# A change to a kernel

A Trainium2 kernel in Tile for eight cores. Each change is traced through the code before it is run; then its result is given, and at the end why.

## The inputs

From the reference program:

~~~python
kernel_name = 'mk_macaron_d2_jaxref_r8_66591e'
~~~

The reference program's inputs, by name, type and shape, before any split over the cores:

~~~text
L0_attn_x: bfloat16 [2, 1024, 128]
L0_attn_Wq: bfloat16 [1024, 128]
L0_attn_Wk: bfloat16 [1024, 128]
L0_attn_Wv: bfloat16 [1024, 128]
L0_attn_Wo: bfloat16 [128, 1024]
L0_ffn_weight: bfloat16 [128, 128]
L0_ffn_bias: bfloat16 [128]
L0_ffn_delta_w: bfloat16 [128, 4]
L0_ffn_delta_act: bfloat16 [1]
L1_attn_W_qkv: bfloat16 [128, 384]
L1_attn_b_qkv: bfloat16 [384]
L1_attn_W_proj: bfloat16 [128, 128]
L1_attn_b_proj: bfloat16 [128]
L1_ffn_gate_w: bfloat16 [16, 128]
L1_ffn_Wg: bfloat16 [16, 512, 128]
L1_ffn_Wu: bfloat16 [16, 512, 128]
L1_ffn_Wd: bfloat16 [16, 128, 512]
L1_ffn_Sg: bfloat16 [256, 128]
L1_ffn_Su: bfloat16 [256, 128]
L1_ffn_Sd: bfloat16 [128, 256]
~~~

## The kernel

This version passes the check below. Parts that the changes do not touch are left out, as marked.

~~~python
import math
import ml_dtypes
import numpy as np
import concourse.bass as bass
from concourse import mybir
ALU = mybir.AluOpType
ACT = mybir.ActivationFunctionType
AX = mybir.AxisListType
F32 = mybir.dt.float32
BF16 = mybir.dt.bfloat16
F16 = mybir.dt.float16
F32R = mybir.dt.float32r
I32 = mybir.dt.int32
LN2 = math.log(2.0)
CORES = [list(range(8))]
SHIFTS = [25, 20, 15, 10, 5]
def input_shard_spec():
    c8 = ("core_a", "core_b", "hbm")
    return {
        "L0_attn_x": (None, c8, None),
        "L0_attn_Wq": (c8, None),
        "L0_attn_Wk": (c8, None),
        "L0_attn_Wv": (c8, None),
        "L0_attn_Wo": (None, c8),
        "L1_ffn_Wg": (c8, None, None),
        "L1_ffn_Wu": (c8, None, None),
        "L1_ffn_Wd": (c8, None, None),
    }
def _bf(a):
    return np.asarray(a, np.float32).astype(ml_dtypes.bfloat16)
def _split3(v):
    v = np.asarray(v, np.float64)
    out = []
    for _ in range(3):
        p = np.asarray(v).astype(np.float16).astype(np.float64)
        out.append(p)
        v = v - p
    return out
BF_COLS = {}
F_COLS = {}
def _pack(parts, cols):
    off = 0
    mats = []
    for name, m in parts:
        full = np.zeros((128, m.shape[1]), np.float64)
        full[: m.shape[0]] = m
        cols[name] = (off, m.shape[0], m.shape[1])
        off += m.shape[1]
        mats.append(full)
    return np.concatenate(mats, 1)
def _tables():
    k = np.arange(128)
    ident = np.eye(128)
    tri = (k[None, :] >= k[:, None]).astype(float)
    strict = (k[:, None] < k[None, :]).astype(float)
# ... lines 56 to 65 left out
    blk1 = (thr[:, None] // 64 == np.arange(2)[None]).astype(float)
    blk2 = ((thr[:, None] // 32 == np.arange(4)[None]) & (thr[:, None] % 32 < 8)).astype(float)
    tri65 = np.concatenate([prefix.astype(float), np.ones((1, 64))], 0)
    iota = np.tile(np.arange(256)[None], (128, 1))
    e_of, thr_of, ch_of = k // 64, (k % 64) // 2, k % 2
    rows = np.arange(96) % 32
# ... lines 72 to 78 left out
    bf = _pack(
        [
            ("ident", ident),
            ("tri", tri),
            ("strict", strict),
            ("negi", -1024.0 * ident),
# ... lines 85 to 118 left out
    qc = np.zeros((8, 128, 1024))
# ... lines 120 to 137 left out
class Kern:
    def __init__(self, tc, ins, outs):
        self.tc, self.nc, self.ins, self.outs = tc, tc.nc, ins, outs
    def bf(self, name):
        o, r, w = BF_COLS[name]
        return self.cbf[0:r, o : o + w]
    def f(self, name):
        o, r, w = F_COLS[name]
        return self.cf[0:r, o : o + w]
    def gather(self, dst, src):
        with self.tc.collective(replica_groups=CORES, shared_outs=[dst[:]], sems=1) as cc:
            (recv,) = cc.sems
            cc.remote_dma_broadcast_einops(dst[:], src[:], remote_sem=recv, repeat="R p f -> S p R f")
            cc.wait_inc(recv, 16, acquire=[dst[:]])
    def alltoall(self, dst, src):
        with self.tc.collective(replica_groups=CORES, shared_outs=[dst[:]], sems=1) as cc:
            (recv,) = cc.sems
            cc.remote_dma_broadcast_einops(dst[:], src[:], remote_sem=recv, rearrange="R p S f -> S p R f")
            cc.wait_inc(recv, 16, acquire=[dst[:]])
    def setup(self):
        nc, C, ins = self.nc, self.C, self.ins
        self.x = self.W.tile([128, 2, 128], F32, name="x0", tag="x0", bufs=1)
        self.xin = C.tile([128, 2, 128], BF16, name="xin")
        nc.sync.dma_start(out=self.xin[:], in_=ins["L0_attn_x"][:, :, :].rearrange("t p d -> p t d"))
        small = C.tile([128, 8], BF16, name="small")
# ... lines 163 to 165 left out
        self.wq0 = C.tile([128, 128], BF16, name="wq0")
        nc.sync.dma_start(out=self.wq0[:], in_=ins["L0_ffn_weight"][:, :])
        self.cf = C.tile([128, self.tb_f.shape[1]], F32, name="cf")
        self.cbf = C.tile([128, self.tb_bf.shape[1]], BF16, name="cbf")
        nc.sync.dma_start(out=self.cf[:, 0:162], in_=self.tb_f[:, 0:162])
        nc.sync.dma_start(out=self.cbf[:], in_=self.tb_bf[:, :])
        self.bias0 = C.tile([1, 128], BF16, name="bias0")
        nc.scalar.dma_start(out=self.bias0[:], in_=ins["L0_ffn_bias"][None, :])
        nc.vector.tensor_copy(out=self.x[:], in_=self.xin[:])
        self.id16 = C.tile([128, 128], F16, name="id16")
        nc.vector.tensor_copy(out=self.id16[:], in_=self.bf("ident"))
        self.rawa = C.tile([128, 4, 128], BF16, name="rawa")
        for i, w in enumerate(("Wq", "Wk", "Wv", "Wo")):
            nc.sync.dma_start(out=self.rawa[:, i, :], in_=ins["L0_attn_" + w][:, :])
    def setup_late(self):
        nc, C, ins = self.nc, self.C, self.ins
        raw = self.W.tile([128, 16, 2, 256], BF16, name="rawm", tag="sel", bufs=1)
# ... lines 183 to 188 left out
        raws = C.tile([128, 3, 2, 128], BF16, name="raws")
# ... lines 190 to 192 left out
        rawg = C.tile([16, 128], BF16, name="rawg")
# ... lines 194 to 197 left out
        self.ints = C.tile([128, self.tb_i.shape[1]], I32, name="ints")
        nc.sync.dma_start(out=self.ints[:], in_=self.tb_i[:, :])
        pid = nc.sync.partition_id()
        self.al = C.tile([128, 2304], F16, name="al")
# ... lines 202 to 204 left out
        self.wpad = C.tile([128, 2, 2, 32], BF16, name="wpad")
        nc.gpsimd.memset(self.wpad[:], 0.0)
        self.bcol = C.tile([128, 2], BF16, name="bcol")
# ... lines 208 to 216 left out
        self.wv2 = C.tile([128, 16], BF16, name="wv2")
        nc.sync.dma_start(out=self.wv2[:], in_=wqkv[:, bass.ds(pid * 16 + 256, 16)])
        self.bv2 = C.tile([128, 16], BF16, name="bv2")
        nc.sync.dma_start(out=self.bv2[:], in_=bqkv[bass.ds(pid * 16 + 256, 16)][None, :].to_broadcast([128, 16]))
        self.wproj = C.tile([128, 128], BF16, name="wproj")
        nc.sync.dma_start(out=self.wproj[:], in_=ins["L1_attn_W_proj"][:, :])
        self.bproj = C.tile([1, 128], BF16, name="bproj")
        nc.sync.dma_start(out=self.bproj[:], in_=ins["L1_attn_b_proj"][None, :])
    def prep_moe_weights(self):
        nc, C = self.nc, self.C
        ident = self.bf("ident")
        self.wT = C.tile([128, 2, 3, 512], BF16, name="wT")
        for e in range(2):
            for i in range(3):
                ps = self.P.tile([128, 4, 128], BF16, name="pst", tag="t")
                for t in range(4):
                    nc.tensor.transpose(ps[:, t, :], self.raw[:, e, i, t, :], ident)
                nc.vector.tensor_copy(out=self.wT[:, e, i, :], in_=ps[:].rearrange("p a b -> p (a b)"))
        self.sT = C.tile([128, 3, 2, 128], BF16, name="sT")
        for i in range(3):
            ps = self.P.tile([128, 2, 128], BF16, name="pst2", tag="t")
            for t in range(2):
                nc.tensor.transpose(ps[:, t, :], self.raws[:, i, t, :], ident)
            nc.vector.tensor_copy(out=self.sT[:, i], in_=ps[:])
        self.gT = C.tile([128, 16], BF16, name="gT")
        ps = self.P.tile([128, 16], BF16, name="pst3", tag="t")
        nc.tensor.transpose(ps[:], self.rawg[:], ident[0:16, 0:16])
        nc.vector.tensor_copy(out=self.gT[:], in_=ps[:])
    def layernorm(self, x, out):
        nc, W = self.nc, self.W
        nt = x.shape[1]
        st = W.tile([128, nt, 6], F32, name="st", tag=f"st{nt}", bufs=2)
        mv = W.tile([128, nt, 2], F32, name="mv", tag=f"mv{nt}", bufs=2)
# ... lines 250 to 252 left out
        rs = W.tile([128, 2, nt], F32, name="rs", tag=f"rs{nt}", bufs=2)
# ... lines 254 to 260 left out
    def transpose_split(self, xn, dst, t):
        nc = self.nc
        ps = self.P.tile([128, 128], F32, name="psts", tag="t")
        nc.tensor.transpose(ps[:], xn, self.f("identf"))
        nc.scalar.copy(out=dst[:, 0, t, :], in_=ps[:])
        nc.vector.tensor_tensor(out=dst[:, 1, t, :], in0=ps[:], in1=dst[:, 0, t, :], op=ALU.subtract)
    def quant(self, x, nb, out, inv_mul, scale_mul, tag):
        nc, W = self.nc, self.W
        def t(shape, dt, n):
            return W.tile(shape, dt, name=tag + n, tag="q" + n + str(nb), bufs=2)
# ... lines 271 to 278 left out
        nc.vector.reciprocal(out=inv[:], in_=p2[:])
        def mul(o, a, m):
            if isinstance(m, float) or m.shape[1] == 1:
                nc.vector.tensor_scalar(out=o, in0=a, scalar1=m, scalar2=None, op0=ALU.mult)
            else:
                nc.vector.tensor_tensor(out=o, in0=a, in1=m, op=ALU.mult)
        mul(inv[:], inv[:], inv_mul)
        sc = t([128, nb], F32, "sc")
# ... lines 287 to 299 left out
    def prep_qffn(self):
        nc, C = self.nc, self.C
        th = C.tile([128, 5], F32, name="th")
        nc.scalar.activation(out=th[:], in_=self.small[:, 0:5], func=ACT.Tanh, scale=4.0)
        dp = C.tile([128, 5], F32, name="dp")
        nc.scalar.activation(out=dp[:], in_=th[:], func=ACT.Exp, scale=0.5 * LN2)
        dm = C.tile([128, 5], F32, name="dm")
# ... lines 307 to 309 left out
        ws = C.tile([128, 5], F32, name="ws")
# ... lines 311 to 313 left out
        wf = C.tile([128, 4, 32], F32, name="wf")
        nc.vector.tensor_copy(out=wf[:].rearrange("p a b -> p (a b)"), in_=self.wq0[:])
        wq = C.tile([128, 4, 32], F32, name="wqq")
        self.quant(wf[:], 4, wq[:], dm[:, 0:4], ws[:, 0:4], "w")
        ps = self.P.tile([128, 128], F32, name="pswq", tag="t")
        nc.tensor.transpose(ps[:], wq[:].rearrange("p a b -> p (a b)"), self.f("identf"))
        self.wqT = C.tile([128, 2, 128], BF16, name="wqT")
        nc.vector.tensor_copy(out=self.wqT[:, 0, :], in_=ps[:])
        nc.vector.tensor_tensor(out=self.wqT[:, 1, :], in0=ps[:], in1=self.wqT[:, 0, :], op=ALU.subtract)
        self.hbias = C.tile([1, 128], BF16, name="hbias")
        nc.vector.tensor_scalar(out=self.hbias[:], in0=self.bias0[:], scalar1=0.5, scalar2=None, op0=ALU.mult)
    def qffn(self, x, out):
        nc, W = self.nc, self.W
        nt = x.shape[1]
        nb = 4 * nt
        xn = W.tile([128, nt, 128], F32, name="xnq", tag=f"xnq{nt}", bufs=2)
        self.layernorm(x, xn)
        y = W.tile([128, nt, 128], BF16, name="yq", tag=f"yq{nt}", bufs=2)
        self.quant(
            xn[:].rearrange("p t (b i) -> p (t b) i", i=32), nb, y[:].rearrange("p t (b i) -> p (t b) i", i=32),
            self.ainv, 0.25, "a",
        )
        ps = self.P.tile([128, nt, 128], BF16, name="pstr", tag="t")
        for t in range(nt):
            nc.tensor.transpose(ps[:, t, :], y[:, t, :], self.bf("ident"))
        yT = W.tile([128, nt, 128], BF16, name="yT", tag=f"yT{nt}", bufs=2)
        nc.scalar.copy(out=yT[:], in_=ps[:])
        ps = self.P.tile([128, nt, 128], F32, name="psf", tag="t")
        for t in range(nt):
            for i in range(2):
                nc.tensor.matmul(ps[:, t, :], yT[:, t, :], self.wqT[:, i, :], start=(i == 0), stop=False)
            nc.tensor.matmul(ps[:, t, :], self.bf("ones")[0:1, :], self.hbias[:], start=False, stop=True)
        nc.vector.tensor_tensor(out=out, in0=ps[:], in1=x, op=ALU.add)
    def prep_attn1(self):
        nc, C = self.nc, self.C
        ps = self.P.tile([128, 3, 128], BF16, name="psw", tag="t")
        for i in range(3):
            nc.tensor.transpose(ps[:, i, :], self.rawa[:, i, :], self.bf("ident"))
        self.waT = C.tile([128, 3, 128], BF16, name="waT")
        nc.vector.tensor_copy(out=self.waT[:], in_=ps[:])
        self.wo = C.tile([65, 2, 129], BF16, name="wo")
        nc.gpsimd.memset(self.wo[:], 0.0)
        nc.gpsimd.memset(self.wo[64:65, :, 128:129], 1.0)
        ps = self.P.tile([64, 2, 128], BF16, name="pswo", tag="t")
        for h in range(2):
            nc.tensor.transpose(ps[:, h, :], self.rawa[:, 3, 64 * h : 64 * h + 64], self.bf("ident"))
        nc.vector.tensor_copy(out=self.wo[0:64, :, 0:128], in_=ps[:])
        self.v1 = C.tile([128, 16, 2, 65], F32R, name="v1")
# ... lines 362 to 364 left out
    def attn1_qkv(self, x):
        nc, W, P = self.nc, self.W, self.P
        xn = W.tile([128, 2, 128], F32, name="xna", tag="xna", bufs=1)
        self.layernorm(x, xn)
        xT = W.tile([128, 2, 2, 128], F16, name="xTa", tag="xTa", bufs=1)
        for t in range(2):
            self.transpose_split(xn[:, t, :], xT, t)
        allT = W.tile([128, 8, 512], F16, name="allT", tag="allT", bufs=1)
        self.gather(allT, xT[:].rearrange("p h t d -> p (h t d)"))
        self.at = allT[:].rearrange("p r (h t d) -> p r h t d", h=2, t=2)
        qk = W.tile([128, 2, 2048], F32, name="qk1", tag="big", bufs=1)
        return qk[:, 0, :], qk[:, 1, :]
    def attn1_proj(self, b, qT, kT):
        nc, P, at = self.nc, self.P, self.at
        for c in range(2):
            ps = P.tile([128, 2, 512], F32, name="psqk", tag="mm")
            for i in (1, 0):
                for hl in range(2):
                    nc.tensor.matmul(
                        ps[:, i, :], self.waT[:, i, :], at[:, 4 * c : 4 * c + 4, hl, b, :],
                        start=(hl == 0), stop=(hl == 1),
                    )
            lo = 1024 * b + 512 * c
            if b == 0:
                nc.scalar.copy(out=kT[:, lo : lo + 512], in_=ps[:, 1])
            else:
                nc.vector.tensor_copy(out=kT[:, lo : lo + 512], in_=ps[:, 1])
            nc.vector.tensor_copy(out=qT[:, lo : lo + 512], in_=ps[:, 0])
            ps = P.tile([128, 4, 2, 64], F32, name="psv", tag="t")
            for t in range(4):
                for hl in range(2):
                    nc.tensor.matmul(
                        ps[:, t].rearrange("p a b -> p (a b)"), at[:, 4 * c + t, hl, b, :], self.waT[:, 2, :],
                        start=(hl == 0), stop=(hl == 1),
                    )
            dst = self.v1[:, 8 * b + 4 * c : 8 * b + 4 * c + 4, :, 0:64]
            if b == 0:
                nc.scalar.copy(out=dst, in_=ps[:])
            else:
                nc.vector.tensor_copy(out=dst, in_=ps[:])
    def attn1_finish(self, send, x, out):
        nc, W = self.nc, self.W
        recv = W.tile([128, 8, 128], F32, name="recv", tag="arecv", bufs=2)
        self.alltoall(recv, send)
        sm = W.tile([128, 128], F32, name="asum", tag="asum", bufs=2)
        nc.vector.tensor_reduce(out=sm[:], in_=recv[:].rearrange("p r d -> p d r"), axis=AX.X, op=ALU.add)
        nc.vector.tensor_tensor(out=out[:, 0, :], in0=sm[:], in1=x[:, 0, :], op=ALU.add)
    def attn1_units(self, b, qc, qT, kT):
        nc, W, P = self.nc, self.W, self.P
        q0 = 512 * qc
        units = [[(kb, q0, 512, 0)] for kb in range(4 * qc)]
        d = 4 * qc
        units += [
            [(d, q0, 512, 0)],
            [(d + 1, q0 + 128, 384, 0), (d + 3, q0 + 384, 128, 384)],
            [(d + 2, q0 + 256, 256, 0)],
        ]
        last = d + 2
        acc = [P.tile([65, 512], F32, name=f"acc{h}", tag="o") for h in range(2)]
        for segs in units:
            n = sum(s[2] for s in segs)
            ps = P.tile([128, 2, 512], F32, name="pss", tag="mm")
            for kb, qs, w, off in segs:
                for h in range(2):
                    nc.tensor.matmul(
                        ps[:, h, off : off + w],
                        kT[64 * h : 64 * h + 64, 1024 * b + 128 * kb : 1024 * b + 128 * kb + 128],
                        qT[64 * h : 64 * h + 64, 1024 * b + qs : 1024 * b + qs + w],
                        start=True, stop=True,
                    )
            th = W.tile([128, 2, 512], F32, name="tanh", tag="tanh", bufs=2)
            nc.scalar.activation(out=th[:, :, 0:n], in_=ps[:, :, 0:n], func=ACT.Tanh, scale=1.0 / 400.0)
            pr = W.tile([128, 2, 512], F32R, name="pr", tag="pr", bufs=4)
            nc.scalar.activation(out=pr[:, :, 0:n], in_=th[:, :, 0:n], func=ACT.Exp, scale=50.0)
            for kb, qs, w, off in segs:
                if kb * 128 == qs:
                    for h, eng in ((0, nc.vector), (1, nc.gpsimd)):
                        eng.tensor_tensor(
                            out=pr[:, h, off : off + 128], in0=pr[:, h, off : off + 128], in1=self.bf("tri"),
                            op=ALU.mult,
                        )
            for kb, qs, w, off in segs:
                for h in range(2):
                    nc.tensor.matmul(
                        acc[h][:, qs - q0 : qs - q0 + w], self.v1[:, 8 * b + kb, h, :], pr[:, h, off : off + w],
                        start=(kb == 0), stop=(kb == last), skip_group_check=True,
                    )
        return acc
    def attn1_tail(self, qc, acc, send, last):
        nc, W, P = self.nc, self.W, self.P
        hi = W.tile([65, 2, 512], BF16, name="ohi", tag="ohi", bufs=2)
        lo = W.tile([65, 2, 512], BF16, name="olo", tag="olo", bufs=2)
        for h in range(2):
            if last:
                nc.scalar.copy(out=hi[:, h, :], in_=acc[h][:])
            else:
                nc.vector.tensor_copy(out=hi[:, h, :], in_=acc[h][:])
            nc.vector.tensor_tensor(out=lo[:, h, :], in0=acc[h][:], in1=hi[:, h, :], op=ALU.subtract)
        for j in range(4):
            pw = P.tile([128, 2, 129], F32, name="pwo", tag="t")
            for h in range(2):
                for i, src in enumerate((hi, lo)):
                    nc.tensor.matmul(
                        pw[:, h, :], src[:, h, 128 * j : 128 * j + 128], self.wo[:, h, :],
                        start=(i == 0), stop=(i == 1), skip_group_check=True,
                    )
            rc = W.tile([128, 2, 1], F32, name="rc", tag="rc", bufs=2)
            nc.vector.reciprocal(out=rc[:], in_=pw[:, :, 128:129])
            tmp = W.tile([128, 128], F32, name="wtmp", tag="wtmp", bufs=2)
            if last:
                nc.scalar.mul(out=tmp[:], in_=pw[:, 0, 0:128], mul=rc[:, 0])
            else:
                nc.vector.tensor_scalar(
                    out=tmp[:], in0=pw[:, 0, 0:128], scalar1=rc[:, 0], scalar2=None, op0=ALU.mult
                )
            nc.vector.scalar_tensor_tensor(
                out=send[:, 4 * qc + j, :], in0=pw[:, 1, 0:128], scalar=rc[:, 1], in1=tmp[:],
                op0=ALU.mult, op1=ALU.add,
            )
    def attn2_qkv(self, x):
        nc, W, P = self.nc, self.W, self.P
        xn = W.tile([128, 2, 128], F32, name="xna2", tag="xna", bufs=1)
        self.layernorm(x, xn)
        pst = P.tile([128, 2, 128], F32, name="pst2a", tag="t")
        xT = W.tile([128, 256], F16, name="xTa2", tag="xTa2", bufs=1)
        for t in range(2):
            nc.tensor.transpose(pst[:, t, :], xn[:, t, :], self.f("identf"))
        nc.vector.tensor_copy(out=xT[:], in_=pst[:].rearrange("p a b -> p (a b)"))
        allT = W.tile([128, 8, 256], F16, name="allT2", tag="allT", bufs=1)
        self.gather(allT, xT)
        at = allT[:].rearrange("p r (t d) -> p r t d", t=2)
        qk = []
        for i in range(2):
            ps = P.tile([128, 2, 512], F32, name="psqk2", tag="mm")
            for c in range(2):
                for g in range(4):
                    nc.tensor.matmul(
                        ps[32 * g : 32 * g + 32, c, :], self.wpad[:, i, g % 2, :],
                        at[:, 4 * c : 4 * c + 4, g // 2, :], start=True, stop=True, tile_position=(0, 32 * g),
                    )
            t = W.tile([128, 1024], F16, name=f"qk2{i}", tag=f"qk2{i}", bufs=1)
            nc.vector.scalar_tensor_tensor(
                out=t[:], in0=ps[:].rearrange("p a b -> p (a b)"), scalar=self.bcol[:, i : i + 1],
                in1=self.al[:, 1024 * i : 1024 * i + 1024], op0=ALU.add, op1=ALU.add,
            )
            qk.append(t)
        qT, kT = qk
        v2 = W.tile([128, 16, 2, 9], F16, name="v2", tag="v2", bufs=1)
        nc.gpsimd.memset(v2[:, :, :, 8:9], 1.0)
        pv = P.tile([128, 16, 2, 8], F32, name="psv2", tag="t")
        for t in range(16):
            nc.tensor.matmul(
                pv[:, t].rearrange("p a b -> p (a b)"), at[:, t % 8, t // 8, :], self.wv2[:],
                start=True, stop=True,
            )
        for h in range(2):
            nc.vector.tensor_tensor(
                out=v2[:, :, h, 0:8], in0=pv[:, :, h, :],
                in1=self.bv2[:, 8 * h : 8 * h + 8].unsqueeze(1).to_broadcast([128, 16, 8]), op=ALU.add,
            )
        return qT, kT, v2
    def attn2_batch(self, b, qT, kT, v2, x, out):
        nc, W, P = self.nc, self.W, self.P
        eh = self.al[:, 2048:2304].rearrange("p (h t) -> p h t", h=2)
        send = W.tile([128, 8, 2, 8], F16, name="send2", tag="send2", bufs=2)
        for qc in range(2):
            acc = P.tile([128, 4, 2, 9], F32, name="acc2", tag="o")
            first = True
            for sb in range(8):
                ps = P.tile([128, 2, 512], F32, name="pss2", tag="mm")
                cut = min(max(128 * (sb + 1) - 512 * qc, 0), 512)
                for lo, hi, rows in ((0, cut, 8), (cut, 512, 14)):
                    if hi <= lo:
                        continue
                    for h in range(2):
                        g = 32 * (2 * b + h)
                        nc.tensor.matmul(
                            ps[:, h, lo:hi], kT[g : g + rows, 128 * sb : 128 * sb + 128],
                            qT[g : g + rows, 512 * qc + lo : 512 * qc + hi], start=True, stop=True,
                            tile_position=(g, 0),
                        )
                pr = W.tile([128, 2, 512], BF16, name="pr2", tag="pr2", bufs=3)
                nc.scalar.activation(out=pr[:], in_=ps[:], func=ACT.Exp, scale=1.0 / math.sqrt(8.0))
                if sb // 4 == qc:
                    o = 128 * (sb % 4)
                    nc.vector.tensor_tensor(
                        out=pr[:, :, o : o + 128], in0=pr[:, :, o : o + 128], in1=eh, op=ALU.mult
                    )
                for qt in range(4):
                    for h in range(2):
                        nc.tensor.matmul(
                            acc[:, qt, h, :], pr[:, h, 128 * qt : 128 * qt + 128], v2[:, 8 * b + sb, h, :],
                            start=first, stop=(sb == 7), skip_group_check=True,
                        )
                        first = False
            rc = W.tile([128, 4, 2, 1], F32, name="rc2", tag="rc2", bufs=2)
            nc.vector.reciprocal(out=rc[:], in_=acc[:, :, :, 8:9])
            nc.vector.tensor_tensor(
                out=send[:, 4 * qc : 4 * qc + 4], in0=acc[:, :, :, 0:8],
                in1=rc[:].to_broadcast([128, 4, 2, 8]), op=ALU.mult,
            )
        recv = W.tile([128, 8, 16], F16, name="recv2", tag="recv2", bufs=2)
        self.alltoall(recv, send[:].rearrange("p s h d -> p s (h d)"))
        pt = P.tile([128, 128], F16, name="pty", tag="t")
        nc.tensor.transpose(pt[:], recv[:].rearrange("p r f -> p (r f)"), self.id16[:])
        yT = W.tile([128, 128], F16, name="yT2", tag="yT2", bufs=2)
        nc.vector.tensor_copy(out=yT[:], in_=pt[:])
        ps = P.tile([128, 128], F32, name="psy", tag="t")
        nc.tensor.matmul(ps[:], yT[:], self.wproj[:], start=True, stop=False)
        nc.tensor.matmul(ps[:], self.bf("ones")[0:1, :], self.bproj[:], start=False, stop=True)
        nc.vector.tensor_tensor(out=out[:, 0, :], in0=ps[:], in1=x[:, 0, :], op=ALU.add)
    def moe(self, x, out):
        nc, W, P = self.nc, self.W, self.P
        ident = self.bf("ident")
        ones = self.bf("ones")
        xn = W.tile([128, 2, 128], F32, name="xnm", tag="xna", bufs=1)
        self.layernorm(x, xn)
        xs = W.tile([128, 256], F16, name="xsm", tag="xsm", bufs=1)
        nc.gpsimd.tensor_copy(out=xs[:], in_=xn[:].rearrange("p t d -> p (t d)"))
        xall = W.tile([128, 8, 256], F16, name="xall", tag="xall", bufs=1)
        self.gather(xall, xs)
        xT2 = W.tile([128, 2, 2, 128], F16, name="xTm", tag="xTa", bufs=1)
# ... lines 587 to 589 left out
        pl = P.tile([128, 2, 16], F32, name="pl", tag="t")
# ... lines 591 to 593 left out
        mx = W.tile([128, 2, 1], F32, name="mx", tag="mx", bufs=2)
        nc.vector.tensor_reduce(out=mx[:], in_=pl[:], axis=AX.X, op=ALU.max)
        lg = W.tile([128, 2, 16], F32, name="lg", tag="lg", bufs=2)
# ... lines 597 to 599 left out
        nc.vector.reciprocal(out=mx[:], in_=mx[:])
        sc = W.tile([128, 8, 2, 2], F32, name="sc", tag="sc", bufs=2)
# ... lines 602 to 605 left out
        scol = W.tile([128, 8, 4], F32, name="scol", tag="scol", bufs=1)
        self.alltoall(scol, sc[:].rearrange("p s t e -> p s (t e)"))
        sflat = scol[:].rearrange("p r f -> p (r f)")
        s3p = W.tile([128, 3, 32], BF16, name="s3p", tag="s3p", bufs=1)
        res = W.tile([128, 32], F32, name="res", tag="res", bufs=1)
# ... lines 611 to 614 left out
        pt = P.tile([96, 128], BF16, name="ptr", tag="t")
        nc.tensor.transpose(pt[:], s3p[:].rearrange("p a b -> p (a b)"), ident)
        sT = W.tile([96, 128], BF16, name="srt", tag="srt", bufs=1)
        nc.vector.tensor_copy(out=sT[:], in_=pt[:])
        pr = P.tile([128, 2, 512], F32, name="prow", tag="mm")
# ... lines 620 to 624 left out
        rows = W.tile([128, 2, 512], F32, name="rows", tag="rows", bufs=1)
# ... lines 626 to 631 left out
        junk = W.tile([128, 1024], BF16, name="junk", tag="junk", bufs=1)
        for r in range(nr + 1):
            last = r == nr
            cnt = W.tile([128, 2], F16, name="cnt", tag="cnt", bufs=2)
# ... lines 636 to 646 left out
            pc = P.tile([128, 64], F32, name="pc", tag="t")
# ... lines 648 to 654 left out
            fl = W.tile([128, 64], F32, name="fl", tag="fl", bufs=2)
# ... lines 656 to 659 left out
            base = W.tile([128, 1], F32, name="base", tag="base", bufs=2)
            nc.vector.tensor_reduce(out=base[:], in_=fl[:], axis=AX.X, op=ALU.max)
            bi = base[:].bitcast(I32)
            if r < nr - 1:
                ncand = W.tile([128, 1], I32, name="ncand", tag="ncand", bufs=2)
                nc.vector.tensor_tensor(out=ncand[:], in0=own[:, r + 1 : r + 2], in1=bi, op=ALU.bitwise_or)
                ncrow = W.tile([128, 64], I32, name="ncrow", tag="ncrow", bufs=2)
# ... lines 667 to 670 left out
            elif r < nr:
                ulp = W.tile([128, 1], I32, name="ulp", tag="ulp", bufs=2)
                nc.vector.tensor_scalar(out=ulp[:], in0=bi, scalar1=0x7F800000, scalar2=None, op0=ALU.bitwise_and)
                uf = ulp[:].bitcast(F32)
                ncand = W.tile([128, 1], F32, name="ncandf", tag="ncandf", bufs=2)
# ... lines 676 to 678 left out
                ncrow = W.tile([128, 64], F32, name="ncrowf", tag="ncrowf", bufs=2)
# ... lines 680 to 683 left out
        prhs = W.tile([128, 2], F32, name="prhs", tag="prhs", bufs=2)
        nc.vector.tensor_scalar(out=prhs[:], in0=self.f("pick"), scalar1=base[:], scalar2=None, op0=ALU.mult)
        pth = P.tile([128, 2], F32, name="pth", tag="t")
        nc.tensor.matmul(pth[:], self.f("onesf"), prhs[:], start=True, stop=True)
        thr = W.tile([128, 2], F32, name="thr", tag="thr", bufs=2)
# ... lines 689 to 691 left out
        mk = W.tile([128, 2, 16, 2], BF16, name="mk", tag="mk", bufs=1)
# ... lines 693 to 695 left out
        ptot = P.tile([64, 1], F32, name="ptot", tag="t")
# ... lines 697 to 699 left out
        ppos = P.tile([128, 64], F32, name="ppos", tag="t")
        nc.tensor.matmul(ppos[:], self.bf("strict"), mkf, start=True, stop=False)
        nc.tensor.matmul(ppos[:], self.bf("negi"), mkf, start=False, stop=False)
        nc.tensor.matmul(ppos[:], totb[:], self.bf("tri65"), start=False, stop=True)
        pos = W.tile([128, 32], F32, name="pos", tag="pos", bufs=1)
# ... lines 705 to 707 left out
        posb = W.tile([128, 16, 2], BF16, name="posb", tag="posb", bufs=1)
        nc.vector.tensor_copy(out=posb[:].rearrange("p t e -> p (t e)"), in_=pos[:])
        sbf = W.tile([128, 32], F16, name="sbf", tag="sbf", bufs=1)
        nc.vector.tensor_copy(out=sbf[:], in_=sflat)
        sel = W.tile([128, 16, 2, 256], BF16, name="sel", tag="sel", bufs=1)
        pg = P.tile([128, 512], F32, name="pg", tag="o")
# ... lines 714 to 724 left out
        xg = W.tile([128, 512], F16, name="xg", tag="xg", bufs=1)
        nc.scalar.copy(out=xg[:, 0:256], in_=pg[:, 0:256])
        nc.vector.tensor_copy(out=xg[:, 256:512], in_=pg[:, 256:512])
        selT = W.tile([128, 4, 2048], BF16, name="selT", tag="big", bufs=1)
        prow = W.tile([128, 2048], BF16, name="posrow", tag="allT", bufs=1)
        for q in range(4):
            pp = P.tile([128, 4, 128], F32, name="pp", tag="t")
# ... lines 732 to 743 left out
        psh = P.tile([128, 2, 2, 256], F32, name="psh", tag="mm")
# ... lines 745 to 747 left out
        sg = W.tile([128, 2, 256], F16, name="sg", tag="sg", bufs=1)
        nc.scalar.activation(out=sg[:], in_=psh[:, 0], func=ACT.Gelu)
        sh = W.tile([128, 2, 256], F16, name="sh", tag="sh", bufs=1)
        nc.vector.tensor_tensor(out=sh[:], in0=psh[:, 1], in1=sg[:], op=ALU.mult)
        hT = W.tile([128, 2, 4, 256], F16, name="hT", tag="hT", bufs=1)
        for e in range(2):
            pgu = []
            for i in range(2):
                ps = P.tile([128, 4, 256], F32, name=f"pgu{i}", tag="mm")
# ... lines 757 to 762 left out
            ge = W.tile([128, 4, 256], F16, name="ge", tag="ge", bufs=2)
            nc.scalar.activation(out=ge[:], in_=pgu[0][:], func=ACT.Gelu)
            nc.vector.tensor_tensor(out=hT[:, e], in0=pgu[1][:], in1=ge[:], op=ALU.mult)
        pw = P.tile([128, 4], F32, name="pw", tag="t")
# ... lines 767 to 774 left out
        wcol = W.tile([128, 4], F32, name="wcol", tag="wcol", bufs=1)
        nc.vector.tensor_copy(out=wcol[:], in_=pw[:])
        po = P.tile([128, 4, 128], F32, name="po", tag="o")
# ... lines 778 to 785 left out
        eo = W.tile([128, 4, 128], F16, name="eo", tag="eo", bufs=1)
# ... lines 787 to 789 left out
        msend = W.tile([128, 8, 256], F16, name="msend", tag="send", bufs=1)
        for q in range(4):
            ps = P.tile([128, 4, 128], F32, name="psc", tag="t")
# ... lines 793 to 804 left out
        recv = W.tile([128, 8, 256], F16, name="mrecv", tag="recv", bufs=1)
        self.alltoall(recv, msend)
        pf = P.tile([128, 2, 128], F32, name="pf", tag="o")
# ... lines 808 to 822 left out
    def finish(self, x):
        nc, W = self.nc, self.W
        xb = W.tile([128, 256], BF16, name="xb", tag="xb", bufs=1)
        nc.vector.tensor_copy(out=xb[:], in_=x.rearrange("p t d -> p (t d)"))
        every = W.tile([128, 8, 256], BF16, name="every", tag="recv", bufs=1)
        self.gather(every, xb)
        ev = every[:].rearrange("p r (t d) -> p r t d", t=2)
        for t, eng in ((0, nc.sync), (1, nc.scalar)):
            eng.dma_start(out=self.outs[0][t].rearrange("(r p) d -> p r d", p=128), in_=ev[:, :, t, :])
    def debug(self, name, x):
        if "dbg_" + name in self.ins:
            self.nc.sync.dma_start(out=self.ins["dbg_" + name][:, :], in_=x)
    def run(self):
        tc, nc = self.tc, self.nc
        bf, f, ints = _tables()
# ... lines 838 to 841 left out
        with (
            tc.tile_pool(name="const", bufs=1) as self.C,
            tc.tile_pool(name="work", bufs=2) as self.W,
            tc.tile_pool(name="psum", bufs=2, space=bass.MemoryType.PSUM) as self.P,
        ):
            self.setup()
            self.setup_late()
            self.totb = self.C.tile([65, 128], BF16, name="totb")
            nc.gpsimd.memset(self.totb[64:65, :], 1024.0)
            self.prep_qffn()
            newx = lambda n: self.W.tile([128, 2, 128], F32, name=n, tag=n, bufs=1)
# ... lines 853 to 857 left out
            qT, kT = self.attn1_qkv(x1[:])
            x2, x3 = newx("x2"), newx("x3")
            self.prep_moe_weights()
            self.attn1_proj(0, qT, kT)
            sends = [self.W.tile([128, 8, 128], F32, name="send", tag="asend", bufs=2) for _ in range(2)]
            for b in range(2):
                one = slice(b, b + 1)
                for qc in range(2):
                    acc = self.attn1_units(b, qc, qT, kT)
                    if (b, qc) == (0, 0):
                        self.attn1_proj(1, qT, kT)
                    self.attn1_tail(qc, acc, sends[b], (b, qc) == (1, 1))
                    if (b, qc) == (1, 0):
                        self.qffn(x2[:, 0:1], x3[:, 0:1])
                self.attn1_finish(sends[b], x1[:, one], x2[:, one])
            self.qffn(x2[:, 1:2], x3[:, 1:2])
            dbg("x2", x2)
            dbg("x3", x3)
            x4 = newx("x4")
            self.moe(x3[:], x4[:])
            dbg("x4", x4)
            x5 = newx("x5")
            qT, kT, v2 = self.attn2_qkv(x4[:])
            for b in range(2):
                self.attn2_batch(b, qT, kT, v2, x4[:, b : b + 1], x5[:, b : b + 1])
            dbg("x5", x5)
            x6 = newx("x6")
            self.moe(x5[:], x6[:])
            self.finish(x6[:])
def kernel(tc, ins, outs):
    Kern(tc, ins, outs).run()
~~~

## The check

Each version is built for the chip and then run in the instruction-level simulator with its race detector on. The run must end, and the outputs must be finite and agree with the reference within bounds. A version can fail by a data race, a semaphore race, a deadlock, NaN or inf, wrong values, a read of memory that it has not written, or a refusal by the build. The simulator fills memory that was never written with NaN and refuses most reads of bytes that still belong to an earlier tile. Tile gives a tile its slot at its first write; tiles of one tag take their slots in the order in which the code first writes them, while other ready work may be reordered; a deadlock over slots is found when the kernel is built.

## Change 1, to the kernel above

~~~diff
--- before.py
+++ after.py
@@ -409,7 +409,7 @@
         sm = W.tile([128, 128], F32, name="asum", tag="asum", bufs=2)
         nc.vector.tensor_reduce(out=sm[:], in_=recv[:].rearrange("p r d -> p d r"), axis=AX.X, op=ALU.add)
         nc.vector.tensor_tensor(out=out[:, 0, :], in0=sm[:], in1=x[:, 0, :], op=ALU.add)
-    def attn1_units(self, b, qc, qT, kT):
+    def attn1_units(self, b, qc, qT, kT, hook=None):
         nc, W, P = self.nc, self.W, self.P
         q0 = 512 * qc
         units = [[(kb, q0, 512, 0)] for kb in range(4 * qc)]
@@ -421,8 +421,7 @@
         ]
         last = d + 2
         acc = [P.tile([65, 512], F32, name=f"acc{h}", tag="o") for h in range(2)]
-        for segs in units:
-            n = sum(s[2] for s in segs)
+        def scores(segs):
             ps = P.tile([128, 2, 512], F32, name="pss", tag="mm")
             for kb, qs, w, off in segs:
                 for h in range(2):
@@ -432,10 +431,17 @@
                         qT[64 * h : 64 * h + 64, 1024 * b + qs : 1024 * b + qs + w],
                         start=True, stop=True,
                     )
+            return ps
+        ps = scores(units[0])
+        for i, segs in enumerate(units):
+            n = sum(s[2] for s in segs)
+            nxt = scores(units[i + 1]) if i + 1 < len(units) else None
             th = W.tile([128, 2, 512], F32, name="tanh", tag="tanh", bufs=2)
             nc.scalar.activation(out=th[:, :, 0:n], in_=ps[:, :, 0:n], func=ACT.Tanh, scale=1.0 / 400.0)
             pr = W.tile([128, 2, 512], F32R, name="pr", tag="pr", bufs=4)
             nc.scalar.activation(out=pr[:, :, 0:n], in_=th[:, :, 0:n], func=ACT.Exp, scale=50.0)
+            if i == 0 and hook is not None:
+                hook()
             for kb, qs, w, off in segs:
                 if kb * 128 == qs:
                     for h, eng in ((0, nc.vector), (1, nc.gpsimd)):
@@ -449,7 +455,81 @@
                         acc[h][:, qs - q0 : qs - q0 + w], self.v1[:, 8 * b + kb, h, :], pr[:, h, off : off + w],
                         start=(kb == 0), stop=(kb == last), skip_group_check=True,
                     )
+            ps = nxt
         return acc
+    def attn1_true_max(self, b, qT, kT, send):
+        nc, W, P = self.nc, self.W, self.P
+        for qt in range(8):
+            n = 128 * (qt + 1)
+            hi = W.tile([65, 2, 512], BF16, name="fhi", tag="ohi", bufs=2)
+            lo = W.tile([65, 2, 512], BF16, name="flo", tag="olo", bufs=2)
+            for h in range(2):
+                hs = slice(64 * h, 64 * h + 64)
+                ps = P.tile([128, 2, 512], F32, name="fps", tag="mm")
+                pf = ps[:].rearrange("p a b -> p (a b)")
+                for c in range(0, n, 512):
+                    w = min(512, n - c)
+                    nc.tensor.matmul(
+                        pf[:, c : c + w], qT[hs, 1024 * b + 128 * qt : 1024 * b + 128 * qt + 128],
+                        kT[hs, 1024 * b + c : 1024 * b + c + w], start=True, stop=True,
+                    )
+                th = W.tile([128, 1024], F32, name="fth", tag="tanh", bufs=2)
+                nc.scalar.activation(out=th[:, 0:n], in_=pf[:, 0:n], func=ACT.Tanh, scale=1.0 / 400.0)
+                nc.vector.scalar_tensor_tensor(
+                    out=th[:, n - 128 : n], in0=self.bf("strict"), scalar=-1e4, in1=th[:, n - 128 : n],
+                    op0=ALU.mult, op1=ALU.add,
+                )
+                nm = W.tile([128, 1], F32, name="fnm", tag="fnm", bufs=2)
+                nc.vector.tensor_reduce(out=nm[:], in_=th[:, 0:n], axis=AX.X, op=ALU.max)
+                nc.vector.tensor_scalar(out=nm[:], in0=nm[:], scalar1=-50.0, scalar2=None, op0=ALU.mult)
+                nc.scalar.activation(out=th[:, 0:n], in_=th[:, 0:n], func=ACT.Exp, scale=50.0, bias=nm[:])
+                pT = W.tile([128, 2, 512], F32R, name="fpT", tag="pr", bufs=4)
+                for c in range(0, n, 512):
+                    w = min(512, n - c)
+                    pt = P.tile([128, 512], F32, name="fpt", tag="t")
+                    for k in range(0, w, 128):
+                        nc.tensor.transpose(pt[:, k : k + 128], th[:, c + k : c + k + 128], self.f("identf"))
+                    nc.vector.tensor_copy(out=pT[:, c // 512, 0:w], in_=pt[:, 0:w])
+                acc = P.tile([65, 128], F32, name="facc", tag="o")
+                for kb in range(qt + 1):
+                    nc.tensor.matmul(
+                        acc[:], self.v1[:, 8 * b + kb, h, :], pT[:, kb // 4, 128 * (kb % 4) : 128 * (kb % 4) + 128],
+                        start=(kb == 0), stop=(kb == qt),
+                    )
+                nc.vector.tensor_copy(out=hi[:, h, 0:128], in_=acc[:])
+                nc.vector.tensor_tensor(out=lo[:, h, 0:128], in0=acc[:], in1=hi[:, h, 0:128], op=ALU.subtract)
+            self.attn1_wo(hi, lo, 0, send[:, qt, :], False)
+    def norm_flag(self, q, k, n, blk, limit):
+        nc, W, P = self.nc, self.W, self.P
+        g = blk.shape[1]
+        mxs = W.tile([128, 2, 4], F32, name="nmx", tag="nmx", bufs=1)
+        nc.gpsimd.memset(mxs[:], 0.0)
+        for i, src in enumerate((q, k)):
+            for c in range(n // 512):
+                sq = W.tile([128, 512], BF16, name="nsq", tag="nsq", bufs=2)
+                v = src[:, 512 * c : 512 * c + 512]
+                nc.gpsimd.tensor_tensor(out=sq[:], in0=v, in1=v, op=ALU.mult)
+                ps = P.tile([128, 4, g], F32, name="nps", tag="t")
+                for j in range(4):
+                    nc.tensor.matmul(ps[:, j, :], sq[:, 128 * j : 128 * j + 128], blk, start=True, stop=True)
+                nc.vector.tensor_reduce(
+                    out=mxs[:, i, c : c + 1], in_=ps[:].rearrange("p a b -> p (a b)"), axis=AX.X, op=ALU.max
+                )
+        m1 = W.tile([128, 2], F32, name="nm1", tag="nm1", bufs=1)
+        nc.vector.tensor_reduce(out=m1[:], in_=mxs[:], axis=AX.X, op=ALU.max)
+        pt = P.tile([2, 128], F32, name="npt", tag="t")
+        nc.tensor.transpose(pt[:], m1[:], self.f("identf"))
+        m2 = W.tile([2, 1], F32, name="nm2", tag="nm2", bufs=1)
+        nc.vector.tensor_reduce(out=m2[:], in_=pt[:], axis=AX.X, op=ALU.max)
+        pt = P.tile([1, 2], F32, name="npt2", tag="t")
+        nc.tensor.matmul(pt[:], m2[:], self.f("identf")[0:2, 0:2], start=True, stop=True)
+        m3 = W.tile([1, 2], F32, name="nm3", tag="nm3", bufs=1)
+        nc.vector.tensor_copy(out=m3[:], in_=pt[:])
+        flag = W.tile([1, 1], I32, name="nflag", tag="nflag", bufs=1)
+        nc.vector.tensor_scalar(
+            out=flag[:], in0=m3[:, 0:1], scalar1=m3[:, 1:2], scalar2=limit * limit, op0=ALU.mult, op1=ALU.is_ge
+        )
+        return nc.values_load(flag[0:1, 0:1], min_val=0, max_val=1)
     def attn1_tail(self, qc, acc, send, last):
         nc, W, P = self.nc, self.W, self.P
         hi = W.tile([65, 2, 512], BF16, name="ohi", tag="ohi", bufs=2)
@@ -461,26 +541,29 @@
                 nc.vector.tensor_copy(out=hi[:, h, :], in_=acc[h][:])
             nc.vector.tensor_tensor(out=lo[:, h, :], in0=acc[h][:], in1=hi[:, h, :], op=ALU.subtract)
         for j in range(4):
-            pw = P.tile([128, 2, 129], F32, name="pwo", tag="t")
-            for h in range(2):
-                for i, src in enumerate((hi, lo)):
-                    nc.tensor.matmul(
-                        pw[:, h, :], src[:, h, 128 * j : 128 * j + 128], self.wo[:, h, :],
-                        start=(i == 0), stop=(i == 1), skip_group_check=True,
-                    )
-            rc = W.tile([128, 2, 1], F32, name="rc", tag="rc", bufs=2)
-            nc.vector.reciprocal(out=rc[:], in_=pw[:, :, 128:129])
-            tmp = W.tile([128, 128], F32, name="wtmp", tag="wtmp", bufs=2)
-            if last:
-                nc.scalar.mul(out=tmp[:], in_=pw[:, 0, 0:128], mul=rc[:, 0])
-            else:
-                nc.vector.tensor_scalar(
-                    out=tmp[:], in0=pw[:, 0, 0:128], scalar1=rc[:, 0], scalar2=None, op0=ALU.mult
+            self.attn1_wo(hi, lo, 128 * j, send[:, 4 * qc + j, :], last)
+    def attn1_wo(self, hi, lo, col, dst, last):
+        nc, W, P = self.nc, self.W, self.P
+        pw = P.tile([128, 2, 129], F32, name="pwo", tag="t")
+        for h in range(2):
+            for i, src in enumerate((hi, lo)):
+                nc.tensor.matmul(
+                    pw[:, h, :], src[:, h, col : col + 128], self.wo[:, h, :],
+                    start=(i == 0), stop=(i == 1), skip_group_check=True,
                 )
-            nc.vector.scalar_tensor_tensor(
-                out=send[:, 4 * qc + j, :], in0=pw[:, 1, 0:128], scalar=rc[:, 1], in1=tmp[:],
-                op0=ALU.mult, op1=ALU.add,
-            )
+        rc = W.tile([128, 2, 1], F32, name="rc", tag="rc", bufs=2)
+        nc.vector.reciprocal(out=rc[:], in_=pw[:, :, 128:129])
+        tmp = W.tile([128, 128], F32, name="wtmp", tag="wtmp", bufs=2)
+        if last:
+            nc.scalar.mul(out=tmp[:], in_=pw[:, 0, 0:128], mul=rc[:, 0])
+        else:
+            nc.vector.tensor_scalar(
+                out=tmp[:], in0=pw[:, 0, 0:128], scalar1=rc[:, 0], scalar2=None, op0=ALU.mult
+            )
+        nc.vector.scalar_tensor_tensor(
+            out=dst, in0=pw[:, 1, 0:128], scalar=rc[:, 1], in1=tmp[:],
+            op0=ALU.mult, op1=ALU.add,
+        )
     def attn2_qkv(self, x):
         nc, W, P = self.nc, self.W, self.P
         xn = W.tile([128, 2, 128], F32, name="xna2", tag="xna", bufs=1)
@@ -523,28 +606,34 @@
                 in1=self.bv2[:, 8 * h : 8 * h + 8].unsqueeze(1).to_broadcast([128, 16, 8]), op=ALU.add,
             )
         return qT, kT, v2
-    def attn2_batch(self, b, qT, kT, v2, x, out):
+    def attn2_units(self, b, qT, kT, v2, send, hook=None):
         nc, W, P = self.nc, self.W, self.P
         eh = self.al[:, 2048:2304].rearrange("p (h t) -> p h t", h=2)
-        send = W.tile([128, 8, 2, 8], F16, name="send2", tag="send2", bufs=2)
+        def scores(qc, sb):
+            ps = P.tile([128, 2, 512], F32, name="pss2", tag="mm")
+            cut = min(max(128 * (sb + 1) - 512 * qc, 0), 512)
+            for lo, hi, rows in ((0, cut, 8), (cut, 512, 14)):
+                if hi <= lo:
+                    continue
+                for h in range(2):
+                    g = 32 * (2 * b + h)
+                    nc.tensor.matmul(
+                        ps[:, h, lo:hi], kT[g : g + rows, 128 * sb : 128 * sb + 128],
+                        qT[g : g + rows, 512 * qc + lo : 512 * qc + hi], start=True, stop=True,
+                        tile_position=(g, 0),
+                    )
+            return ps
+        ps = scores(0, 0)
         for qc in range(2):
             acc = P.tile([128, 4, 2, 9], F32, name="acc2", tag="o")
             first = True
             for sb in range(8):
-                ps = P.tile([128, 2, 512], F32, name="pss2", tag="mm")
-                cut = min(max(128 * (sb + 1) - 512 * qc, 0), 512)
-                for lo, hi, rows in ((0, cut, 8), (cut, 512, 14)):
-                    if hi <= lo:
-                        continue
-                    for h in range(2):
-                        g = 32 * (2 * b + h)
-                        nc.tensor.matmul(
-                            ps[:, h, lo:hi], kT[g : g + rows, 128 * sb : 128 * sb + 128],
-                            qT[g : g + rows, 512 * qc + lo : 512 * qc + hi], start=True, stop=True,
-                            tile_position=(g, 0),
-                        )
+                nxt = scores(qc + (sb + 1) // 8, (sb + 1) % 8) if (qc, sb) != (1, 7) else None
                 pr = W.tile([128, 2, 512], BF16, name="pr2", tag="pr2", bufs=3)
                 nc.scalar.activation(out=pr[:], in_=ps[:], func=ACT.Exp, scale=1.0 / math.sqrt(8.0))
+                ps = nxt
+                if (qc, sb) == (0, 0) and hook is not None:
+                    hook()
                 if sb // 4 == qc:
                     o = 128 * (sb % 4)
                     nc.vector.tensor_tensor(
@@ -563,6 +652,49 @@
                 out=send[:, 4 * qc : 4 * qc + 4], in0=acc[:, :, :, 0:8],
                 in1=rc[:].to_broadcast([128, 4, 2, 8]), op=ALU.mult,
             )
+    def attn2_true_max(self, b, qT, kT, v2, send):
+        nc, W, P = self.nc, self.W, self.P
+        sc = 1.0 / math.sqrt(8.0)
+        for qt in range(8):
+            for h in range(2):
+                g = 32 * (2 * b + h)
+                pss = []
+                for rows in (8, 14):
+                    ps = P.tile([128, 2, 512], F32, name="fps2", tag="mm")
+                    for c in range(2):
+                        nc.tensor.matmul(
+                            ps[:, c, :], qT[g : g + rows, 128 * qt : 128 * qt + 128],
+                            kT[g : g + rows, 512 * c : 512 * c + 512], start=True, stop=True, tile_position=(g, 0),
+                        )
+                    pss.append(ps)
+                th = W.tile([128, 2, 512], F32, name="fth2", tag="tanh", bufs=2)
+                nc.vector.tensor_copy(out=th[:], in_=pss[0][:])
+                nc.vector.tensor_tensor(out=th[:], in0=pss[1][:], in1=th[:], op=ALU.min)
+                nm = W.tile([128, 1], F32, name="fnm2", tag="fnm", bufs=2)
+                nc.vector.tensor_reduce(out=nm[:], in_=th[:].rearrange("p a b -> p (a b)"), axis=AX.X, op=ALU.max)
+                nc.vector.tensor_scalar(out=nm[:], in0=nm[:], scalar1=-sc, scalar2=None, op0=ALU.mult)
+                pr = W.tile([128, 2, 512], BF16, name="fpr2", tag="pr2", bufs=3)
+                nc.scalar.activation(out=pr[:], in_=th[:], func=ACT.Exp, scale=sc, bias=nm[:])
+                pt = P.tile([128, 8, 128], BF16, name="fpt2", tag="t")
+                for k in range(8):
+                    nc.tensor.transpose(
+                        pt[:, k, :], pr[:, k // 4, 128 * (k % 4) : 128 * (k % 4) + 128], self.bf("ident")
+                    )
+                pT = W.tile([128, 2, 512], BF16, name="fpT2", tag="pr2", bufs=3)
+                nc.vector.tensor_copy(out=pT[:].rearrange("p a b -> p (a b)"), in_=pt[:].rearrange("p a b -> p (a b)"))
+                acc = P.tile([128, 9], F32, name="facc2", tag="o")
+                for k in range(8):
+                    nc.tensor.matmul(
+                        acc[:], pT[:, k // 4, 128 * (k % 4) : 128 * (k % 4) + 128], v2[:, 8 * b + k, h, :],
+                        start=(k == 0), stop=(k == 7),
+                    )
+                rc = W.tile([128, 1], F32, name="frc2", tag="frc2", bufs=2)
+                nc.vector.reciprocal(out=rc[:], in_=acc[:, 8:9])
+                nc.vector.tensor_scalar(
+                    out=send[:, qt, h, :], in0=acc[:, 0:8], scalar1=rc[:], scalar2=None, op0=ALU.mult
+                )
+    def attn2_finish(self, send, x, out):
+        nc, W, P = self.nc, self.W, self.P
         recv = W.tile([128, 8, 16], F16, name="recv2", tag="recv2", bufs=2)
         self.alltoall(recv, send[:].rearrange("p s h d -> p s (h d)"))
         pt = P.tile([128, 128], F16, name="pty", tag="t")
@@ -860,16 +992,23 @@
             self.prep_moe_weights()
             self.attn1_proj(0, qT, kT)
             sends = [self.W.tile([128, 8, 128], F32, name="send", tag="asend", bufs=2) for _ in range(2)]
-            for b in range(2):
+            def done(b):
                 one = slice(b, b + 1)
-                for qc in range(2):
-                    acc = self.attn1_units(b, qc, qT, kT)
-                    if (b, qc) == (0, 0):
-                        self.attn1_proj(1, qT, kT)
-                    self.attn1_tail(qc, acc, sends[b], (b, qc) == (1, 1))
-                    if (b, qc) == (1, 0):
-                        self.qffn(x2[:, 0:1], x3[:, 0:1])
+                with tc.If(self.unsafe > 0):
+                    self.attn1_true_max(b, qT, kT, sends[b])
                 self.attn1_finish(sends[b], x1[:, one], x2[:, one])
+            acc = self.attn1_units(0, 0, qT, kT)
+            self.attn1_proj(1, qT, kT)
+            self.attn1_tail(0, acc, sends[0], False)
+            acc = self.attn1_units(0, 1, qT, kT)
+            self.unsafe = self.norm_flag(qT, kT, 2048, self.bf("blk1"), 8 * 40.0)
+            self.attn1_tail(1, acc, sends[0], False)
+            acc = self.attn1_units(1, 0, qT, kT, lambda: done(0))
+            self.attn1_tail(0, acc, sends[1], False)
+            self.qffn(x2[:, 0:1], x3[:, 0:1])
+            acc = self.attn1_units(1, 1, qT, kT)
+            self.attn1_tail(1, acc, sends[1], True)
+            done(1)
             self.qffn(x2[:, 1:2], x3[:, 1:2])
             dbg("x2", x2)
             dbg("x3", x3)
@@ -878,8 +1017,16 @@
             dbg("x4", x4)
             x5 = newx("x5")
             qT, kT, v2 = self.attn2_qkv(x4[:])
-            for b in range(2):
-                self.attn2_batch(b, qT, kT, v2, x4[:, b : b + 1], x5[:, b : b + 1])
+            send2 = [self.W.tile([128, 8, 2, 8], F16, name="send2", tag="send2", bufs=2) for _ in range(2)]
+            def done2(b):
+                one = slice(b, b + 1)
+                with tc.If(self.unsafe2 > 0):
+                    self.attn2_true_max(b, qT, kT, v2, send2[b])
+                self.attn2_finish(send2[b], x4[:, one], x5[:, one])
+            self.attn2_units(0, qT, kT, v2, send2[0])
+            self.unsafe2 = self.norm_flag(qT, kT, 1024, self.bf("blk2"), math.sqrt(8.0) * 70.0)
+            self.attn2_units(1, qT, kT, v2, send2[1], lambda: done2(0))
+            done2(1)
             dbg("x5", x5)
             x6 = newx("x6")
             self.moe(x5[:], x6[:])
~~~

### Trace

1. Hunks in order.
 - `attn1_units` gains `hook`. Score matmuls move into `scores(segs)`, issued one unit ahead (tag "mm"), and `hook()` runs after the Exp of unit 0.
 - New `attn1_true_max`: tags "ohi", "olo", "mm", "tanh", "fnm", "pr", "t", "o"; writes `send[:, qt, :]`.
 - New `norm_flag`: tags "nmx", "nsq", "nm1", "nm2", "nm3", "nflag" and "t"; returns `nc.values_load(...)`.
 - `attn1_tail` hands its inner body to `attn1_wo` (tags "t", "rc", "wtmp").
 - `attn2_batch` splits into `attn2_units` (one score ahead), `attn2_true_max` (tags "mm", "tanh", "fnm", "pr2", "t", "o", "frc2") and `attn2_finish`.
 - `run` calls these with `tc.If(self.unsafe > 0)` and `tc.If(self.unsafe2 > 0)`.

2. Does the lookahead in `attn1_units` starve tag "mm"? The psum pool has `bufs=2`. For qc=0 there are three units. `ps = scores(units[0])` takes slot A, and at i=0 `nxt = scores(units[1])` takes B. The Tanh of unit 0 is the last reader of A. At i=1 `scores(units[2])` needs A, whose reader was already written. At i=2 `nxt` is None. For qc=1 there are seven units; at i=3 unit 4 needs the slot of unit 2, whose Tanh was at i=2. No first write needs a tile whose reader waits on that write. `ps = nxt` stands at the end of the body, and `i` is not rebound inside the loop.

3. Is the accumulation unchanged? `start=(kb == 0)` and `stop=(kb == last)` stay. For qc=0 unit 0 covers all 512 columns with kb=0, so every later matmul adds onto set bits. Each head has its own bank under tag "o". Score matmuls for h=0 and h=1 use row groups 0 and 64 but go to `ps[:, h, ...]`, different banks, so the Trainium skill's collision rule for different row tiles in one bank is not met.

4. What is live when `done(0)` runs inside `attn1_units(1, 0, ...)`? "mm": unit 0's tile was read by Tanh, and unit 1's tile is held until after the hook. "tanh": unit 0's `th` was read by Exp. "pr": one of four is held. "o": the two `acc` tiles have had no first write, so they hold no slot, and the accumulators of (0,1) were read out by `attn1_tail(1, acc, sends[0], False)` before. `facc` therefore gets a slot.

5. Can `attn1_true_max` finish with one "mm" slot? Each `fps` is read only by its own Tanh, so the next `fps` waits on that Tanh alone. Slots come from a free pool, so one free slot can serve in succession. qt=0: n=128, one matmul and one transpose. qt=3: n=512, one chunk. qt=7: n=1024, c=0 and 512, banks 0 and 1 of `fps`; `fpt` is [128,512] F32, 2048 bytes, one bank. `fpT` has three slots of "pr" beside the held one. "ohi" and "olo" take one tile per qt from two, read by `attn1_wo`. This closes with each release depending on earlier instructions.

6. Does the branch compute the same thing if taken? Scores have queries on partitions, and `strict` is 1 where column exceeds row, so -1e4 lands on future keys of the diagonal block `th[:, n - 128 : n]`. Exp uses scale 50 and bias -50·max. After transposing, keys lie on partitions, and `v1` block `8 * b + kb` matches `pT[:, kb // 4, ...]`. The common factor drops out in `attn1_wo`, which divides by column 128. `send[:, qt, :]` equals the former index `4 * qc + j`.

7. `norm_flag`, by hand. qT is SBUF F32 (tag "big"), so GpSimd may read it. n=2048 gives c=0..3, filling `mxs[:, i, 0..3]`. Each c has four matmuls of K=128 tokens-out 128 by g columns, each start and stop, in one bank; nothing there accumulates across matmuls, so clearing bits is harmless. n=1024 fills c=0,1, and the memset supplies columns 2,3 with 0, harmless for a maximum of squares. `m1` [128,2] transposes to [2,128], reduces to [2,1], and the matmul with a 2×2 identity gives [1,2]. Flag = q²max · k²max ≥ limit², written as I32 0 or 1. The operands are one SBUF input, a pointer scalar on the same partition and an immediate: legal.

8. Are `blk1` and `blk2` packed? Both are computed in the printed `_tables` lines, but the list between is left out; nothing printed decides it. In attention 2 the square covers all 128 rows; `t` is written on all of them, since `ps[32 * g : 32 * g + 32, c, :]` runs over g=0..3. An F16 value squared fits BF16's range, so rows that `blk2` weights with 0 give 0 while the operands are finite; `al` itself is left out.

9. Is the flag loaded before use, and its slot safe? `self.unsafe` is set before the call with `lambda: done(0)`; `self.unsafe2` before `done2(0)`. "nflag" has one slot; its second write comes after both first If blocks, and its dependency on the load of the first is Tile's tracked read.

10. `attn2_units`: at (0,0) `nxt = scores(0, 1)`; at (0,7) `qc + 8 // 8` gives (1,0); at (1,7) `nxt` is None. `cut` for (1,0) is max(128-512,0)=0, so only the 14-row range is issued, as the bounds demand. `first = True` is reset per `acc2`, so only one start clears that bank; the remaining columns overwrite at first touch.

11. `attn2_true_max` holds two "mm" tiles in `pss` while the hook leaves only one free. A deadlock? `pss[0]`'s sole reader is `tensor_copy(out=th[:], in_=pss[0][:])`, which does not need `pss[1]`. The matmul into `pss[1]` waits for that copy; the copy needs only `th`, and "tanh" has two slots. Reordering of other ready work lets the copy precede the blocked matmul, even though it is written after. Then `min` frees `pss[1]` for the next head. The graph has no cycle. This depends on the scheduler applying that rule inside an If body, and remains the tightest spot.

12. Other tags there. "pr2" has three slots: one held by unit (0,0), one `fpr2`, one `fpT2`; the next `fpr2` waits on the transposes, already written. `fpt2` is [128,8,128] BF16, 2048 bytes. `in0=pss[1]` is PSUM and `in1=th` SBUF, so the one-PSUM-input limit holds. "o": the `acc2` of the hooked call is unwritten at the hook.

13. Sends: `attn2_units` writes both qc halves of `send2[b]` before `attn2_finish` reads, so an untaken If leaves no unwritten bytes. The same holds for `sends`, with both tails ahead of each `done`. Two slots hold two live tiles. The alltoall stands outside the If, so every core performs it whatever its flag.

14. Space: about 2 KiB for "nsq" plus small padded tiles; the other new tiles reuse tags at no greater size (`fth` 4096 bytes equals "tanh"). PSUM remains 4+2+2 banks.

15. Weighing: no certain fault appears. The riskiest access is the second `pss` tile under the held lookahead, closed by `nc.vector.tensor_copy(out=th[:], in_=pss[0][:])`, which frees its slot independently. Should it fail, a build-time deadlock is the likeliest form. The forecast is a pass.

Verdict before the run: it passes the check (chance of passing: 70 in 100).

### Result

The version deadlocked.

~~~text
concourse.bass_interp.DeadlockException: Deadlock detected!
Tile fps_745 (needed by I-742, BassTileConditionalBlock from kernel.py::997) is waiting for a slot of tag 'mm' of pool 'psum' (bufs=2); only 1 of that tag's slots is held (by pss_733), but this control-flow block can't start until as many are free as its body uses.
If the tiles on a line above must be live at the same time, raise bufs= for their tag or give some of them another tag.
Core 0, ins I-1250, InstRemoteDMABroadcastHostgenTriggerAnt from kernel.py::155 deadlocked waiting for instruction I-1166, InstTensorScalarPtr from kernel.py::563 to complete in instruction I-1250
Core 0, ins I-1250, InstRemoteDMABroadcastHostgenTriggerAnt from kernel.py::155 deadlocked waiting for instruction I-838, InstTensorScalarPtr from kernel.py::563 to complete in instruction I-1250
Core 0, ins I-1251, InstRemoteWaitInc from kernel.py::156 deadlocked waiting f
~~~

## Trying a fix

The first line says conditional block I-742 cannot start: `fps_745` needs tag "mm", bufs=2, with one slot held by `pss_733`. In `attn1_units(1, 0, ...)`, `nxt = scores(units[1])` precedes `hook()`, but its Tanh follows it. Step 5's succession through one slot therefore fails: a block needs its whole slot count free at entry, and waiting makes a cycle. The other lines, I-1250 on I-1166 and I-838, are later sends behind it; I-1251's is cut. The lookahead placed before the hook set it off. The repair must leave every tag the body uses free: score unit 1 after the hook. Unit 0's `pr` is also held while `fpT` likely uses all four "pr" slots, so `fpT` moves to idle "rows". `attn2_units` repeats both slips, with `nxt` and "pr2"; its branch takes idle "pr".

~~~diff
--- before.py
+++ after.py
@@ -436,5 +436,5 @@
         for i, segs in enumerate(units):
             n = sum(s[2] for s in segs)
-            nxt = scores(units[i + 1]) if i + 1 < len(units) else None
+            nxt = scores(units[i + 1]) if i + 1 < len(units) and (i > 0 or hook is None) else None
             th = W.tile([128, 2, 512], F32, name="tanh", tag="tanh", bufs=2)
             nc.scalar.activation(out=th[:, :, 0:n], in_=ps[:, :, 0:n], func=ACT.Tanh, scale=1.0 / 400.0)
@@ -443,4 +443,5 @@
             if i == 0 and hook is not None:
                 hook()
+                nxt = scores(units[1])
             for kb, qs, w, off in segs:
                 if kb * 128 == qs:
@@ -484,5 +485,5 @@
                 nc.vector.tensor_scalar(out=nm[:], in0=nm[:], scalar1=-50.0, scalar2=None, op0=ALU.mult)
                 nc.scalar.activation(out=th[:, 0:n], in_=th[:, 0:n], func=ACT.Exp, scale=50.0, bias=nm[:])
-                pT = W.tile([128, 2, 512], F32R, name="fpT", tag="pr", bufs=4)
+                pT = W.tile([128, 2, 512], F32R, name="fpT", tag="rows", bufs=1)
                 for c in range(0, n, 512):
                     w = min(512, n - c)
@@ -629,10 +630,12 @@
             first = True
             for sb in range(8):
-                nxt = scores(qc + (sb + 1) // 8, (sb + 1) % 8) if (qc, sb) != (1, 7) else None
+                hooked = (qc, sb) == (0, 0) and hook is not None
+                nxt = scores(qc + (sb + 1) // 8, (sb + 1) % 8) if (qc, sb) != (1, 7) and not hooked else None
                 pr = W.tile([128, 2, 512], BF16, name="pr2", tag="pr2", bufs=3)
                 nc.scalar.activation(out=pr[:], in_=ps[:], func=ACT.Exp, scale=1.0 / math.sqrt(8.0))
                 ps = nxt
-                if (qc, sb) == (0, 0) and hook is not None:
+                if hooked:
                     hook()
+                    ps = scores(0, 1)
                 if sb // 4 == qc:
                     o = 128 * (sb % 4)
@@ -674,5 +677,5 @@
                 nc.vector.tensor_reduce(out=nm[:], in_=th[:].rearrange("p a b -> p (a b)"), axis=AX.X, op=ALU.max)
                 nc.vector.tensor_scalar(out=nm[:], in0=nm[:], scalar1=-sc, scalar2=None, op0=ALU.mult)
-                pr = W.tile([128, 2, 512], BF16, name="fpr2", tag="pr2", bufs=3)
+                pr = W.tile([128, 2, 512], BF16, name="fpr2", tag="pr", bufs=4)
                 nc.scalar.activation(out=pr[:], in_=th[:], func=ACT.Exp, scale=sc, bias=nm[:])
                 pt = P.tile([128, 8, 128], BF16, name="fpt2", tag="t")
@@ -681,5 +684,5 @@
                         pt[:, k, :], pr[:, k // 4, 128 * (k % 4) : 128 * (k % 4) + 128], self.bf("ident")
                     )
-                pT = W.tile([128, 2, 512], BF16, name="fpT2", tag="pr2", bufs=3)
+                pT = W.tile([128, 2, 512], BF16, name="fpT2", tag="pr", bufs=4)
                 nc.vector.tensor_copy(out=pT[:].rearrange("p a b -> p (a b)"), in_=pt[:].rearrange("p a b -> p (a b)"))
                 acc = P.tile([128, 9], F32, name="facc2", tag="o")
~~~

At each hook, unit 0's "mm" and "tanh" readers already stand before the block, the accumulators are unwritten, and the held `pr` or `pr2` tile no longer shares a tag with the body. Both blocks can then enter. No space is added: `fpT` fits the 4096-byte "rows" slot, and the attention 2 tiles fit "pr". The remaining risk is a later fault hidden by this deadlock, such as the flag load or a left-out table; passing is likelier. Chance of passing: 80 in 100.

The patched version passed the check.

The run confirms that both blocks now enter; no run tested the tag moves to "rows" and "pr" alone, and the patched version was not run on a chip. The patch cures the fault, giving up the lookahead of one unit at each hook. "later sends behind it" is false: I-1250 is a single send, printed twice, waiting on two tensor instructions. Whether the flagged branches compute correct values is not shown.

## Why change 1 failed

The rule that decides is in the message: a control-flow block "can't start until as many are free as its body uses". `with tc.If(self.unsafe > 0)` makes `attn1_true_max` such a block, and its 16 `fps` tiles (8 `qt` × 2 `h`) call for both "mm" slots.

What closes the cycle is tag order. The held lookahead tile is freed by the Tanh of unit 1, which first-writes a `th` of tag "tanh". The body's `fth` tiles share that tag and come first in code order. So the Tanh waits for the block, and the block for the Tanh.

Order of tag "o" likewise puts the first write of `acc`, and with it the release of unit 0's `pr`, behind `facc`. A body that takes "pr" slots would likely stall on that; no run showed this second stall separately.

The attention code printed before the change had no If and no lookahead.

On a chip. The build stops while the instructions are being ordered, so no program exists and nothing reaches a chip.

The trace in hindsight. Step 5 went wrong: "Slots come from a free pool, so one free slot can serve in succession." That treats the If body as ordinary instructions which take slots one by one. The block starts as one unit, so the slot that step 4 counted as held by unit 1 is decisive.

Step 11 asked about deadlock at the second If and closed it on the same assumption: "Reordering of other ready work lets the copy precede the blocked matmul". It guarded only two tiles inside the body, not the block's start.

Steps 4 and 12 took an unwritten `acc` or `acc2` as harmless because it holds no slot. That is enough for tag "o" itself: the patched version leaves `facc` and `facc2` there and passes. It is not enough for the held `pr`, whose release waits behind the block. The slot counts of step 5 for "pr" and of step 12 for "pr2" likely fail for that reason: the bodies write 16 `fpT` tiles and 32 `fpr2` and `fpT2` tiles, so each block likely asks for every slot of its tag. Step 15 named a build-time deadlock as the likeliest failure but placed it at `pss` in the second block.

To carry over. When a `tc.If` block is moved into the middle of a software-pipelined loop, compare, for every tag its body uses, the free slots at that point with the body's need. For each slot held, check that its release needs nothing that waits for the block, such as a first write that tag order puts after the block or data that the block writes.
